# A change to a kernel

A Trainium2 kernel in raw Bass. Each change is traced through the code before it is run; then its result is given, and at the end why.

## The inputs

From the reference program:

~~~python
kernel_name = 'mk_adaln_d2_jaxref_r8_0a8568'
~~~

The reference program's inputs, by name, type and shape:

~~~text
L0_attn_x: float32 [8, 512, 128]
L0_attn_ddlerp_w: float32 [128, 128]
L0_attn_mix_r: float32 [128]
L0_attn_mix_k: float32 [128]
L0_attn_mix_v: float32 [128]
L0_attn_mix_g: float32 [128]
L0_attn_mix_w: float32 [128]
L0_attn_r_w: float32 [128, 128]
L0_attn_k_w: float32 [128, 128]
L0_attn_v_w: float32 [128, 128]
L0_attn_g_w: float32 [128, 128]
L0_attn_w_w: float32 [128, 128]
L0_attn_out_w: float32 [128, 128]
L0_attn_gn_weight: float32 [128]
L0_attn_gn_bias: float32 [128]
L0_ffn_ln_scale: float32 [128]
L0_ffn_ln_bias: float32 [128]
L0_ffn_gate_w: float32 [8, 128]
L0_ffn_Wg: float32 [8, 128, 256]
L0_ffn_Wu: float32 [8, 128, 256]
L0_ffn_Wd: float32 [8, 256, 128]
L0_ffn_sWg: float32 [128, 256]
L0_ffn_sWu: float32 [128, 256]
L0_ffn_sWd: float32 [256, 128]
L0_c: float32 [8, 128]
L0_wmod: float32 [128, 768]
L1_attn_pos_emb: float32 [1024, 128]
L1_attn_global_memory: float32 [1, 64, 128]
L1_attn_conv_w: float32 [128, 128, 4]
L1_attn_conv_b: float32 [128]
L1_attn_gate_w: float32 [256, 128]
L1_attn_gate_b: float32 [128]
L1_attn_out_w: float32 [128, 128]
L1_attn_out_b: float32 [128]
L1_ffn_Wgate: float32 [128, 8]
L1_ffn_bgate: float32 [8]
L1_ffn_W1: float32 [8, 128, 256]
L1_ffn_b1: float32 [8, 256]
L1_ffn_W2: float32 [8, 128, 256]
L1_ffn_b2: float32 [8, 256]
L1_ffn_Wg: float32 [8, 256, 256]
L1_ffn_bg: float32 [8, 256]
L1_ffn_Wl: float32 [8, 256, 256]
L1_ffn_bl: float32 [8, 256]
L1_ffn_W3: float32 [8, 256, 128]
L1_ffn_b3: float32 [8, 128]
L1_c: float32 [8, 128]
L1_wmod: float32 [128, 768]
~~~

## The kernel

This version passes the check below. Parts that the changes do not touch are left out, as marked.

~~~python
from contextlib import ExitStack
import concourse.bass as bass
from concourse import mybir
F32 = mybir.dt.float32
I32 = mybir.dt.int32
U32 = mybir.dt.uint32
ALU = mybir.AluOpType
ACT = mybir.ActivationFunctionType
AX = mybir.AxisListType.X
P = 128
NB, T = 8, 512
NT = T // P
H, DH = 16, 8
E, F = 8, 256
FC = F // P
# ... lines 16 to 18 left out
NHG = H // HG
CAP = NB * T + P
MAXB = 2 * NB * T // P + E
YPAD = 2 * NB * T
ROW = P + 2
# ... lines 24 to 38 left out
def build(nc, io):
    nc.disable_value_cache = True
    with ExitStack() as ctx:
# ... lines 42 to 52 left out
        b12 = sb("b12", [P, E, 2 * F])
        wrep = b12[:, 0:4, :].rearrange("p a n -> p (a n)").rearrange("p (i j n) -> p i j n", i=2, j=DH)
# ... lines 55 to 61 left out
        gatetmp = sb("gatetmp", [P, E])
        rbias = sb("rbias", [P, 2, E])
        wsh = sb("wsh", [P, 2 * F])
        wshd = sb("wshd", [P, FC, P])
        w0uv = sb("w0uv", [P, E, 2 * F])
        w0d = sb("w0d", [P, E, FC, P])
        w12 = sb("w12", [P, E, 2 * F])
        wgl = sb("wgl", [P, E, FC, 2 * F])
        w1d = sb("w1d", [P, E, FC, P])
        bgl = w0uv
        b3 = w0d[:, 0:4, :, :].rearrange("p a c n -> p (a c) n")
        posT = sb("posT", [P, T])
        convw = sb("convw", [P, 4, P])
        gwT = sb("gwT", [P, 2, P])
        wo1 = sb("wo1", [P, P])
        outb = sb("outb", [1, P])
        ones1 = sb("ones1", [1, P])
        gtT = sb("gtT", [P, 2 * G])
        x = sb("x", [P, NT, P])
        X = x[:, :, :]
        xh = sb("xh", [P, NT, P])
        hh = sb("hh", [P, 2, T])
        acc, h2T = hh[:, 0, :].rearrange("p (t d) -> p t d", t=NT), hh[:, 1, :]
        pay = sb("pay", [P, 2, NT, ROW])
        h2 = pay[:, 0, :, 0:P]
        stats, mv = sb("stats", [P, NT, 6]), sb("mv", [P, NT, 2])
        veps, rstd = sb("veps", [P, NT]), sb("rstd", [P, NT])
        nhalf = sb("nhalf", [P, NT])
        hT = sb("hT", [P, T + 1])
        rows = sb("rows", [P, 12, T])
        dT, tT, eT, aT_, bT_, xr, xv, kS, dec, gs, tg, y1 = (rows[:, i, :] for i in range(12))
        gm = [w0uv[:, 4 * i:4 * i + 4, :].rearrange("p a (c k) -> p (a c) k", k=2 * G) for i in range(2)]
        w0d_rows = w0d[:, :, :, :].rearrange("p a c n -> p (a c n)").rearrange("p (a n) -> p a n", n=T)
        lgT = [rows[:, 3:5, :], w0d_rows[:, 0:2, :]]
        oT = w0d_rows[:, 2, :]
        xhf = w0d_rows[:, 3, :].rearrange("p (t d) -> p t d", t=NT)
        h2T1 = rows[:, 8, :]
        xTs = [hT[:, 1:T + 1], wsh[:, :]]
        xf = wa0[:, 0:NT, :]
        statsf, mvf = sb("statsf", [P, NT, 6]), sb("mvf", [P, NT, 2])
        vepsf, rstdf = sb("vepsf", [P, NT]), sb("rstdf", [P, NT])
        mgb = wa0[:, NT, :]
        eT2 = rows[:, 9:11, :].rearrange("p a (c k) -> p a c k", c=HG)
        region = sb("region", [P, H, T])
        xm = [region[:, 8 * i:8 * i + 8, :].rearrange("p a (c k) -> p (a c) k", k=2 * P) for i in range(2)]
        yin = rows[:, 6:8, :].rearrange("p a n -> p (a n)").rearrange("p (t k d) -> p t k d", t=NT, k=2)
        mods = region[0:NB, 0:4, :].rearrange("b (l x) n -> b l x n", l=2)[:, :, 0, :].rearrange("b l (k d) -> b l k d", k=4)
        msg, mab = region[0:NB, 8:10, :].rearrange("b l (k d) -> b l k d", k=4), region[0:NB, 10:12, :].rearrange("b l (k d) -> b l k d", k=4)
        wmod = region[:, 12:15, :].rearrange("p a t -> p (a t)").rearrange("p (l n) -> p l n", l=2)
        lnb_bc = region[:, 15, 0:P]
        kv, st, rS, pr = (region[:, 2 * i:2 * i + 2, :] for i in range(4))
        late = wgl[:, :, :, :].rearrange("p e c n -> p (e c) n")
        xrs, xvs = (xr, late[:, 0, :]), (xv, late[:, 1, :])
        kSs, decs = (kS, late[:, 2, :]), (dec, late[:, 3, :])
        gss = (gs, late[:, 4, :])
        sq, accS = late[:, 5, :], late[:, 6, :]
        xa, xha, xd, on = (late[:, i, :].rearrange("p (t d) -> p t d", t=NT) for i in range(7, 11))
        mgd = late[:, 11, 0:P]
        s_sb = late[:, 12:14, :]
        a_sb = late[:, 14:16, :]
        xins = (sb("xin", [P, 2, HB, ROW])[:, :, :, :],
                region[:, 5:8, :].rearrange("p a n -> p (a n)")[:, 0:2 * HB * ROW].rearrange("p (h k n) -> p h k n", h=2, k=HB))
        bxT = rows[:, 0:2, :]
        bS = rows[:, 2:6, :]
        bZ = rows[:, 6:8, :].rearrange("p a (c n) -> p (a c) n", c=2)
        bT = rows[:, 8:10, :].rearrange("p a (c n) -> p (a c) n", c=2)
        bO = rows[:, 10:12, :].rearrange("p a (c n) -> p (a c) n", c=2)
        bG = region[:, 0:2, :].rearrange("p a (c n) -> p (a c) n", c=2)
        bYs = tuple(r.rearrange("p h (k d) -> p h k d", k=HB) for r in (region[:, 2:4, :], hh[:, :, :]))
        bYb = region[:, 4, :].rearrange("p (k d) -> p k d", k=HB)
        gnr = sb("gnr", [P, 3, NT * H])
        owg = sb("owg", [P, P])
        obg = sb("obg", [1, P])
        lg = sb("lg", [P, NT, E])
        srt, ex = sb("srt", [P, NT, E]), sb("ex", [P, NT, E])
        idx = sb("idx", [P, NT, E], U32)
        idxf = sb("idxf", [P, NT, E])
        rsm = sb("rsm", [P, 6, NT])
        oh = sb("oh", [P, 2, NT, E])
        msum = sb("msum", [P, NT, E])
        base = sb("base", [P, NT + 1, E])
        pos = sb("pos", [P, NT, E])
        slotf = sb("slotf", [P, 2, NT])
        slot = sb("slot", [P, 2, NT], U32)
        dcur = sb("dcur", [P, 2, NT])
        tnb = sb("tnb", [1, 3, E])
        tnbi = sb("tnbi", [1, E], I32)
        tcmp = region[0:1, 6:8, :].rearrange("p a n -> p (a n)")[:, 0:MAXB * E].rearrange("p (j e) -> p j e", e=E)
        tf = sb("tf", [1, 4, MAXB])
        tab = sb("tab", [1, 2, MAXB], I32)
        padrow = sb("padrow", [1, E], I32)
        vaug = [sb(f"vaug{i}", [P, NT, H, DH + 1]) for i in range(2)]
        gaug = [sb(f"gaug{i}", [P, H, DH + 1]) for i in range(2)]
        eG = hh[:, :, :].rearrange("p a (h k) -> p a h k", h=HG)
        eL = sb("eL", [P, 2, HG, P])[:, :, :, :]
        eS = (eG, eL)
# ... lines 158 to 164 stand in the diff
                 "b_uv b_su b_a b_y b_acc b_x c_x0 st_x0 st_x1 st_xf load_f load_k load_bias load_a load_b0 load_d st_a a_ac f_x pad load_b "
                 "m_tab q_m q_p q_f scattered pay_free copied "
                 "c_xh1 c_tr c_hT c_xT c_conv c_comp c_gaug_t c_gaug c_gm c_xm c_va_t c_va "
                 "c_S c_mx c_sub c_exp c_tr2 c_ev c_pv c_rec c_nrm c_ntr c_nev c_gate c_tm c_dl c_mix c_oT c_owg "
                 "c_proj c_x c_xh2 c_h2p c_h2T c_lg r1 r1d r1x r1t r1w "
                 "c_h2").split()
        M_NAMES = "ld00 ld01 ld10 ld11 sc00 sc01 sc10 sc11 tin xT up s z tz zT dn s2 g o to oT out yb y".split()
        names += [f"load_y{b}" for b in range(NB // 2)]
        names += ["m_" + n for n in M_NAMES]
        class Semaphores(dict):
            def __missing__(self, name):
                assert name in names, name
                self[name] = sem(name)
                return self[name]
        S = Semaphores()
        R_STEPS = (19, 18)
        ROUTE_BANK = (6, 2)
        block = ctx.enter_context(nc.Block())
        def bc(ap, n, axis):
            ap = ap.unsqueeze(axis)
            shape = list(ap.shape)
            shape[axis] = n
            return ap.to_broadcast(shape)
# ... lines 188 to 194 stand in the diff
                 (w12[:, :, :], io["w12"]), (w1d[:, :, :, :], io["w1d"]),
                 (io["slots"][E * CAP:E * CAP + E * P, :], io["padrows"][E * P:2 * E * P, :])]
        rows_of = lambda ap: ap.rearrange("b (t p) d -> b p t d", p=P)
        xsrc, xres = rows_of(io["x"]), rows_of(io["xres"])
        yres = io["y"][0:YPAD, :].rearrange("(b t p k) d -> b p t k d", b=NB, t=NT, k=2)
        xall = region[:, NB:2 * NB, :].rearrange("p b (t d) -> p b t d", t=NT)
        gball = w0d[:, 4:8, :, :].rearrange("p a c n -> p (a c) n")
        yall = wgl[:, :, :, :].rearrange("p b c (t d) -> p b (c t d)", d=P).rearrange("p b (t k d) -> p b t k d", t=NT, k=2)
        xout = io["out"].rearrange("b (t p) d -> b p t d", p=P)
        SCAT = 2 * NT * 16
        TAB_STEPS, Q_STEPS, MOD_STEPS = 17, 12, 6
        SCALE = float(DH) ** -0.5
        NU = NT * 2 * NHG
        STEP_OF, total_steps = {}, 0
        for u in range(NU):
            total_steps += 1 if (u // NHG) % 2 == 0 else 2
            STEP_OF[u] = total_steps
        def score_bank(u):
            return (0, 1, 7)[u % NU % 3]
        def steps(b, u):
            return b * total_steps + STEP_OF[u] if u >= 0 else (b - 1) * total_steps + STEP_OF[u + NU]
        def attention_rows(eng, front, step):
            front(0, 0)
            step(0, 0, True, False, True)
            with eng.Fori(0, NB // 2 - 1) as g:
                step(g * 2 + 1, 1, True, True, True)
                step(g * 2 + 2, 0, True, True, True)
            step(NB - 1, 1, True, True, False)
            step(NB, 0, False, True, False)
        def passes(eng, l, body):
            with eng.Fori(0, PASSES // 2) as i:
                body(i * 2 + l * PASSES, i, 0, False)
                body(i * 2 + (l * PASSES + 1), i, 1, False)
            body((l + 1) * PASSES - 1, PASSES // 2, 0, True)
        def experts_of(engine, l, g):
            n = (g - l * PASSES) * 2 * HB
            ap = tab[0:1, 1, n:n + 2 * HB] if isinstance(n, int) else tab[0:1, 1, bass.ds(n, 2 * HB)]
            return nc.values_load_multi_w_load_instructions(ap, engines=[engine], min_val=0, max_val=E - 1)[1]
        def uses(l, i, p):
            return i + l * ((PASSES + 1) // 2 - p)
        def blk(ap, l, g, h, k):
            n = (g - l * PASSES) * 2 * HB + h * HB + k
            return ap[:, n:n + 1] if isinstance(n, int) else ap[:, bass.ds(n, 1)]
        TICKS = 2 * DH
        def recurrent_rows(eng, front, step):
            front(0, 0)
            step(0, 0, True, False, True, False)
            step(1, 1, True, True, True, False)
            step(2, 0, True, True, True, True)
            with eng.Fori(1, NB // 2 - 1) as g:
                step(g * 2 + 1, 1, True, True, True, True)
                step(g * 2 + 2, 0, True, True, True, True)
            step(NB - 1, 1, True, True, False, True)
            step(NB, 0, False, True, False, True)
            step(NB + 1, 1, False, False, False, True)
        def settled(eng):
            eng.sem_inc(S["settled"], 1)
        def pad_rows(eng, engine, e0):
            rows_ = nc.values_load_multi_w_load_instructions(padrow[0:1, e0:e0 + E // 2], engines=[engine], min_val=0,
                                                             max_val=(E - 1) * CAP + NB * T)[1]
            for e in range(e0, e0 + E // 2):
                eng.dma_start(io["slots"][bass.ds(rows_[e - e0], P), :], io["padrows"][e * P:(e + 1) * P, :]).then_inc(S["pad"], 16)
        @block.sync
# ... lines 258 to 270 stand in the diff
                sp.wait_ge(S["pad"], (l + 1) * E * 16)
                def load_half(g, p, h):
                    n = (g - l * PASSES) * 2 * HB + h * HB
                    ap = tab[0:1, 0, n:n + HB] if isinstance(n, int) else tab[0:1, 0, bass.ds(n, HB)]
                    r = nc.values_load_multi_w_load_instructions(ap, engines=[mybir.EngineType.SP], min_val=0,
                                                                 max_val=E * CAP + (E - 1) * P)[1]
                    for k in range(HB):
                        sp.dma_start(xins[p][:, h, k, :], io["slots"][bass.ds(r[k], P), :]).then_inc(S[f"m_ld{p}{h}"], 16)
                def load_next(g, i, p):
                    for h in range(2):
                        sp.wait_ge(S[f"m_sc{p}{h}"], uses(l, i, p) * 16 * HB)
                        settled(sp)
                        load_half(g, p, h)
                for p in range(2):
# ... lines 285 to 291 stand in the diff
                load_next((l + 1) * PASSES - 1, PASSES // 2, 0)
            def all_scattered(l):
                for p in range(2):
                    for h in range(2):
                        sp.wait_ge(S[f"m_sc{p}{h}"], uses(l + 1, 0, p) * 16 * HB)
            def one(ap, b):
                return ap[b:b + 1] if isinstance(b, int) else ap[bass.ds(b, 1)]
# ... lines 299 to 305 stand in the diff
                    settled(sp)
                    load_a(i + 1)
                if prev2:
                    sp.dma_start(xd, one(xres, i - 2).squeeze(0)).then_inc(S["load_d"], 16)
                    sp.dma_start(mgd, one(io["mods"][0, :, M_GB * P:(M_GB + 1) * P], i - 2).squeeze(0).partition_broadcast(P)).then_inc(S["load_d"], 16)
                if prev:
                    sp.dma_start(X, one(xsrc, i - 1).squeeze(0)).then_inc(S["load_b0"], 16)
                    sp.dma_start(mrow[:, :, :].rearrange("p k d -> p (k d)"),
                                 one(io["mods"][0, :, :], i - 1).squeeze(0).partition_broadcast(P)).then_inc(S["load_b0"], 16)
                if prev2:
                    sp.wait_ge(S["b_x"], (i - 2) * 2 + 2)
                    settled(sp)
                    sp.dma_start(one(xres, i - 2).squeeze(0), xd).then_inc(S["st_x0"], 16)
                    sp.wait_ge(S["st_x0"], (i - 2) * 16 + 16)
                    settled(sp)
                if prev:
                    sp.wait_ge(S["a_h2"], (i - 1) * 2 + 2)
                    settled(sp)
                    sp.dma_start(one(xres, i - 1).squeeze(0), X).then_inc(S["st_a"], 16)
# ... lines 325 to 333 stand in the diff
                sp.dma_start(yin, one(yres, b).squeeze(0)).then_inc(S["load_f"], 16)
                sp.dma_start(mgb, one(io["mods"][0, :, M_GB * P:(M_GB + 1) * P], b).squeeze(0).partition_broadcast(P)).then_inc(S["load_f"], 16)
            def store_front(b):
                sp.wait_ge(S["c_x0"], b * 3 + 3)
                settled(sp)
                sp.dma_start(one(xres, b).squeeze(0), xf).then_inc(S["st_xf"], 16)
                sp.wait_ge(S["st_xf"], b * 16 + 16)
                settled(sp)
            def front(b, p):
                load_front(b)
                store_front(b)
            def step(i, p, units, prev, nxt):
                if nxt:
                    sp.wait_ge(S["c_xh1"], i * NT + NT)
                    settled(sp)
                    load_front(i + 1)
                if prev:
                    sp.dma_start(X, one(xres, i - 1).squeeze(0)).then_inc(S["load_k"], 16)
                    sp.dma_start(mrow[:, :, :].rearrange("p k d -> p (k d)"),
                                 one(io["mods"][1, :, :], i - 1).squeeze(0).partition_broadcast(P)).then_inc(S["load_k"], 16)
                if nxt:
                    store_front(i + 1)
                if prev:
                    sp.wait_ge(S["c_h2"], (i - 1) * 2 + 2)
                    settled(sp)
                    sp.dma_start(one(xres, i - 1).squeeze(0), X).then_inc(S["st_x1"], 16)
                    sp.wait_ge(S["st_x1"], (i - 1) * 16 + 16)
# ... lines 361 to 367 stand in the diff
            for b in range(NB):
                sp.dma_start(yall[:, b, :, :, :], yres[b]).then_inc(S[f"load_y{b // 2}"], 16)
            for b in range(NB):
                sp.wait_ge(S["f_x"], b * 3 + 3)
                sp.dma_start(xout[b], xall[:, b, :, :]).then_inc(S["stored"], 16)
            sp.wait_ge(S["stored"], NB * 16)
        Xf = X.rearrange("p t d -> p (t d)")
        @block.vector
        def _(v):
            V = nc.vector
            def ln_stats(src, s, b, stats=stats, mv=mv):
                for t in range(NT):
                    V.bn_stats(stats[:, t, :], src[:, t, :]).then_inc(S[s], 1)
                v.wait_ge(S[s], b * 8 + 4)
                settled(v)
                for t in range(NT):
                    V.bn_aggr(mv[:, t, :], stats[:, t, :]).then_inc(S[s], 1)
                v.wait_ge(S[s], b * 8 + 8)
            def router(layer, b, eps, half):
                s = S[f"r{layer}"]
                n = [0]
                def link(ins, wait=True):
                    n[0] += 1
                    ins.then_inc(s, 1)
                    if wait:
                        v.wait_ge(s, b * R_STEPS[layer] + n[0])
                if half == 1:
                    n[0] = R_STEPS[layer] - 6
                    weights(layer, b, eps, link)
                    assert n[0] == R_STEPS[layer], n[0]
                    return
                ps = bank[ROUTE_BANK[layer]][:, 0:NT * E].rearrange("p (t e) -> p t e", e=E)
                v.wait_ge(S["a_lg" if layer == 0 else "c_lg"], b + 1)
                if layer == 0:
                    v.wait_ge(S["a_rs3"], 2 * b + 2)
                    link(V.tensor_tensor(lg[:, :, :], ps, bc(rstd[:, :], E, 2), ALU.mult))
                    link(V.tensor_tensor(lg[:, :, :], lg[:, :, :], bc(rbias[:, 0, :], NT, 1), ALU.add))
                else:
                    link(V.tensor_tensor(lg[:, :, :], ps, bc(rbias[:, 1, :], NT, 1), ALU.add))
                settled(v)
                for t in range(NT):
                    link(V.max(srt[:, t, :], lg[:, t, :]), wait=t == NT - 1)
                settled(v)
# ... lines 411 to 449 left out
            def start_counts():
                V.tensor_copy(base[:, 0, :], consts[:, C_BASE:C_BASE + E]).then_inc(S["prep_q"], 1)
                V.tensor_copy(dcur[:, :, :].rearrange("p k t -> p (k t)"), consts[:, C_DST:C_DST + 2 * NT]).then_inc(S["prep_q"], 1)
# ... lines 453 to 464 left out
                link(V.tensor_scalar(tnbi[:, :], nbf, P - 1.0, None, ALU.add))
                link(V.tensor_scalar(tnbi[:, :], tnbi[:, :], 7, None, ALU.logical_shift_right))
                link(V.tensor_copy(nbf, tnbi[:, :]))
                link(V.memset(one, 1.0))
                link(V.tensor_tensor_scan(out=cum, data0=one, data1=nbf, initial=0.0, op0=ALU.mult, op1=ALU.add))
                link(V.tensor_tensor(tcmp, bc(blk, E, 2), bc(cum, MAXB, 1), ALU.is_ge))
                link(V.tensor_reduce(ej, tcmp, axis=AX, op=ALU.add))
                link(V.tensor_tensor(tcmp, tcmp, bc(nbf, MAXB, 1), ALU.mult))
                link(V.tensor_reduce(sj, tcmp, axis=AX, op=ALU.add))
                link(V.tensor_tensor(sj, blk, sj, ALU.subtract))
                link(V.tensor_scalar(sj, sj, float(P), None, ALU.mult))
                link(V.scalar_tensor_tensor(out=rj, in0=ej, scalar=float(CAP), in1=sj, op0=ALU.mult, op1=ALU.add))
                link(V.tensor_scalar(mj, ej, E - 1.0, None, ALU.min))
                link(V.tensor_copy(tab[:, 0, :], rj))
                link(V.tensor_copy(tab[:, 1, :], mj))
                assert n[0] == TAB_STEPS
            def experts(l):
                def m(x):
                    return S["m_" + x]
                def first(h):
                    for k in range(HB):
                        n = g * 2 * HB + h * HB + k
                        if l == 1:
                            v.wait_ge(m("up"), n + 1)
                            V.tensor_tensor(bS[:, k, :], bank[k][:, :], b12[:, bass.ds(ex_of[h][k], 1), :].squeeze(1), ALU.add).then_inc(m("s"), 1)
                            v.wait_ge(m("s"), n - L1 + 1)
                            V.tensor_tensor(bZ[:, k, :], bS[:, k, 0:F], bS[:, k, F:2 * F], ALU.mult).then_inc(m("z"), 1)
                        else:
                            v.wait_ge(m("g"), n + 1)
                            V.tensor_tensor(bZ[:, k, :], bG[:, k, :], bank[k][:, F:2 * F], ALU.mult).then_inc(m("z"), 1)
                def second(h):
                    v.wait_ge(S["load_bias"], 32)
                    for k in range(HB + 1):
                        n = g * 2 * HB + h * HB + k
                        if k < HB:
                            v.wait_ge(m("dn"), n - L1 + 1)
                            V.tensor_tensor(bS[:, k, :], bank[k][:, :], bgl[:, bass.ds(ex_of[h][k], 1), :].squeeze(1), ALU.add).then_inc(m("s2"), 1)
                        if k:
                            v.wait_ge(m("g"), n)
                            V.tensor_tensor(bO[:, k - 1, :], bG[:, k - 1, :], bS[:, k - 1, F:2 * F], ALU.mult).then_inc(m("o"), 1)
                def last(h):
                    for k in range(HB):
                        n = g * 2 * HB + h * HB + k
# ... lines 508 to 513 stand in the diff
                def body(g_, i, p, last_):
                    nonlocal g, ex_of
                    g = g_
                    if l == 0:
                        first(0)
                        first(1)
                    else:
                        ex = experts_of(mybir.EngineType.DVE, l, g)
                        ex_of = (ex[:HB], ex[HB:])
                        first(0)
                        second(0)
                        first(1)
                        last(0)
                        second(1)
                        last(1)
                g = ex_of = None
                passes(v, l, body)
            def add_experts(b, sem_, X, gate, yin=yin):
                y = yin[:, :, 0, :]
                V.tensor_tensor(y, y, yin[:, :, 1, :], ALU.add).then_inc(S[sem_], 1)
                v.wait_ge(S[sem_], 3 * b + 1)
                V.tensor_tensor(y, y, bc(gate, NT, 1), ALU.mult).then_inc(S[sem_], 1)
                v.wait_ge(S[sem_], 3 * b + 2)
                V.tensor_tensor(X, X, y, ALU.add).then_inc(S[sem_], 1)
                v.wait_ge(S[sem_], 3 * b + 3)
            v.wait_ge(S["load_w"], 16 * len(loads))
            V.memset(nhalf[:, :], -0.5).then_inc(S["prep_v"], 1)
            V.memset(ones1[:, :], 1.0).then_inc(S["prep_v"], 1)
            V.memset(hT[:, 0:1], 0.0).then_inc(S["prep_v"], 1)
            for i in range(2):
                V.memset(vaug[i][:, :, :, :], 1.0).then_inc(S["prep_v"], 1)
                V.memset(gaug[i][:, :, :], 1.0).then_inc(S["prep_v"], 1)
            for i, (w, m) in enumerate(((W_K, V_MIXK), (W_G, V_MIXG), (W_W, V_MIXW))):
                V.tensor_scalar(wmix[:, i, :], wa0[:, w, :], vecs[:, m:m + 1], None, ALU.mult).then_inc(S["prep_v"], 1)
            for i, w in enumerate((W_R, W_V)):
                for j in range(DH):
                    src = wa0[:, w, :].rearrange("p (h c) -> p h c", c=DH)[:, :, j]
                    V.tensor_copy(wrep[:, i, j, :].rearrange("p (h c) -> p h c", c=DH), bc(src, DH, 2)).then_inc(S["prep_v"], 1)
            V.tensor_scalar(gnv[:, 0:2], vecs[:, V_GNW:V_GNB + 1], 0.5, None, ALU.mult).then_inc(S["prep_v"], 1)
            V.tensor_scalar(gnv[:, 2:3], vecs[:, V_GATEB:V_GATEB + 1], 0.5, None, ALU.mult).then_inc(S["prep_v"], 1)
            V.tensor_copy(lnb_bc, vecs[:, V_LNB:V_LNB + 1].to_broadcast([P, P])).then_inc(S["prep_v"], 1)
            V.tensor_scalar(gatetmp[:, :], gate0[:, :], vecs[:, V_LNS:V_LNS + 1], None, ALU.mult).then_inc(S["prep_v"], 1)
            start_counts()
            v.wait_ge(S["small_mm"], 1)
            V.tensor_tensor(gatec[:, 0, :], gatetmp[:, :], bank[7][:, 0:E], ALU.subtract).then_inc(S["small_ev"], 1)
            V.tensor_copy(rbias[:, 0, :], bank[7][:, E:2 * E]).then_inc(S["small_ev"], 1)
            mT = bank[7][:, 64:64 + 8 * NB].rearrange("p (l k b) -> p l k b", l=2, k=4)
            V.tensor_copy(modT[:, :, 0:4:2, :], mT[:, :, 0:4:2, :]).then_inc(S["small_ev"], 1)
            V.tensor_scalar(modT[:, :, 1:4:2, :], mT[:, :, 1:4:2, :], 1.0, None, ALU.add).then_inc(S["small_ev"], 1)
            for l in range(2):
                v.wait_ge(S["mod_mm"], l + 1)
                V.tensor_copy(mods[:, l, :, :], bank[l][0:NB, :].rearrange("b (k d) -> b k d", k=4)).then_inc(S["mod_ev"], 1)
            v.wait_ge(S["mod_ev"], 2)
            V.tensor_scalar(mods[:, :, M_CB, :], mods[:, :, M_CB, :], 1.0, None, ALU.add).then_inc(S["mod_done"], 1)
            v.wait_ge(S["mod_done"], 1)
            V.tensor_scalar(msg, mods, 0.0, 2.0, ALU.is_ge, ALU.mult).then_inc(S["mod_done"], 1)
            V.scalar_tensor_tensor(out=mab, in0=mods, scalar=-1.0, in1=mods, op0=ALU.mult, op1=ALU.max).then_inc(S["mod_done"], 1)
            v.wait_ge(S["mod_done"], 3)
            V.tensor_scalar(mab, mab, 0.25, None, ALU.max).then_inc(S["mod_done"], 1)
            v.wait_ge(S["mod_done"], 4)
            for k in (M_GA, M_GB):
                V.scalar_tensor_tensor(out=mods[:, :, k, :], in0=msg[:, :, k, :], scalar=-1.0, in1=mab[:, :, k, :], op0=ALU.add,
                                       op1=ALU.mult).then_inc(S["mod_done"], 1)
            v.wait_ge(S["mod_done"], MOD_STEPS)
            v.wait_ge(S["prep_q"], 2)
            def stats_first(b):
                v.wait_ge(S["load_a"], 16 * b + 16)
                ln_stats(xa, "ln1_st", b, statsf, mvf)
# ... lines 582 to 607 left out
                V.tensor_tensor(kv[:, j % 2, :], kSs[p], bank[3][:, :], ALU.mult).then_inc(S["a_kv"], 1)
# ... lines 609 to 711 left out
            v.wait_ge(S["prep_q"], 4)
# ... lines 713 to 725 left out
            def unit_max(b, u):
                src = (u // NHG) % 2
                ps = bank[score_bank(u)][:, :].rearrange("p (h k) -> p h k", h=HG)
                v.wait_ge(S["c_S"], b * NU + u + 1)
                if src == 0:
# ... lines 731 to 734 left out
            def less_max(b, u, first):
                src = (u // NHG) % 2
                ps = bank[score_bank(u)][:, :].rearrange("p (h k) -> p h k", h=HG)
                parts = [(0, P, 0, P)] if src == 0 else [(0, WIN, 0, WIN), (WIN, P, WIN, P)]
                v.wait_ge(S["c_mx"], steps(b, u))
                last = max(w for w in range(-NU, u) if (w % NU // NHG) % 2 == src and w % 2 == u % 2)
                if last >= 0 or not first:
                    v.wait_ge(S["c_tr2"], b * NU + last + 1)
                for (p0, p1, k0, k1) in parts:
                    V.tensor_tensor(eS[src][p0:p1, u % 2, :, k0:k1], ps[p0:p1, :, k0:k1],
# ... lines 745 to 817 left out
            V.memset(eL, 0.0).then_inc(S["prep_v"], 1)
            v.wait_ge(S["prep_v"], 31)
# ... lines 820 to 822 left out
            v.wait_ge(S["load_x"], 16 * (1 + NB))
# ... lines 824 to 827 left out
        def _(p):
            G_ = nc.gpsimd
            def ln_scale(s_stats, s_rs, b, veps=veps, mv=mv, rstd=rstd):
                p.wait_ge(S[s_stats], 8 * b + 8)
                settled(p)
# ... lines 833 to 836 left out
            def normalise(s_xh, b, xh=xh, x=x, mv=mv, rstd=rstd):
                for t in range(NT):
                    if t == 0:
                        settled(p)
                    G_.tensor_scalar(xh[:, t, :], x[:, t, :], mv[:, t, 0:1], rstd[:, t:t + 1], ALU.subtract,
                                     ALU.mult).then_inc(S[s_xh], 1)
            def scatter(l, b, k):
# ... lines 844 to 848 left out
                settled(p)
                for t in range(NT):
                    p.indirect_dma_start(io["slots"], bass.IndirectOffsetOnAxis(ap=slot[:, k, t:t + 1], axis=0),
# ... lines 852 to 855 left out
            def results(l):
                def body(g, i, par, last):
                    for h in range(2):
                        for k in range(HB):
                            p.wait_ge(S["m_y"], g * 2 * HB + h * HB + k + 2)
                            settled(p)
                            p.indirect_dma_start(io["y"], bass.IndirectOffsetOnAxis(ap=xins[par][:, h, k, P + 1:P + 2].bitcast(U32), axis=0),
                                                 bYs[par][:, h, k, :], None).then_inc(S[f"m_sc{par}{h}"], 16)
                passes(p, l, body)
            p.wait_ge(S["mod_done"], MOD_STEPS)
            p.sem_inc(S["pay_free"], 1)
            def norm_first(b):
                ln_scale("ln1_st", "ln1_rs", b, vepsf, mvf, rstdf)
                normalise("a_xh1", b, xha, xa, mvf, rstdf)
            def decay(b, p_):
                p.wait_ge(S["a_tz"], b + 1)
                settled(p)
# ... lines 873 to 913 left out
            def local_keys(b, q, half):
                p.wait_ge(S["c_xT"], b + 1)
                settled(p)
# ... lines 917 to 952 left out
        def _(a):
            A = nc.scalar
            a.wait_ge(S["load_w"], 16 * len(loads))
            for l in range(2):
                A.activation(siluc[:, l, :], cT[:, l, :], ACT.Silu).then_inc(S["silu_c"], 1)
            a.wait_ge(S["small_ev"], 4)
            a.wait_ge(S["prep_v"], 30)
# ... lines 960 to 1032 left out
            def experts(l):
# ... lines 1034 to 1050 left out
                def weigh(h, k):
# ... lines 1052 to 1055 left out
                    src = bank[7][:, k * P:(k + 1) * P] if l == 0 else bYb[:, k, :]
                    A.activation(bY[:, h, k, :], src, ACT.Copy, scale=xin[:, h, k, P:P + 1]).then_inc(m("y"), 1)
# ... lines 1058 to 1121 left out
            def exps(b, u):
                src = (u // NHG) % 2
                parts = [(0, P, 0, P)] if src == 0 else [(0, WIN, 0, WIN), (WIN, P, WIN, P)]
                a.wait_ge(S["c_sub"], steps(b, u))
                for (p0, p1, k0, k1) in parts:
                    e_ = eS[src][p0:p1, u % 2, :, k0:k1]
# ... lines 1128 to 1182 left out
        def _(t_):
# ... lines 1184 to 1186 left out
            def transposes(out_bank, src):
                for t in range(NT):
                    ins = nc.tensor.transpose(out_bank[:, tile(t)], src[:, t, :], ident)
                return ins
            def project(out, src, layer):
                for t in range(NT):
                    ins = M(out[:, tile(t)], src[:, tile(t)], owg[:, :], start=True, stop=layer == 0)
# ... lines 1194 to 1205 left out
            t_.wait_ge(S["load_w"], 16 * len(loads))
            t_.wait_ge(S["prep_v"], 30)
            t_.wait_ge(S["silu_c"], 2)
# ... lines 1209 to 1214 left out
            ins.then_inc(S["small_mm"], 1)
            for l in range(2):
                M(bank[l][0:NB, 0:3 * P], siluc[:, l, :], wmod[:, l, 2 * P:5 * P], start=True, stop=True)
                M(bank[l][0:NB, 3 * P:4 * P], siluc[:, l, :], wmod[:, l, 5 * P:6 * P], start=True, stop=True).then_inc(S["mod_mm"], 1)
            t_.wait_ge(S["mod_done"], MOD_STEPS)
            t_.wait_ge(S["small_ev"], 4)
# ... lines 1221 to 1259 left out
            def up(b, c):
                M(bank[(0, 2)[c]][:, :], wsh[:, tile(c)], h2T, start=True, stop=True)
                M(bank[(1, 5)[c]][:, :], wsh[:, F + c * P:F + (c + 1) * P], h2T, start=True, stop=True).then_inc(S["b_uv"], 1)
            def step(i, p, units, prev, nxt, prev2):
                a, b, c, q = i + 1, i - 1, i - 2, 1 - p
                for t in range(TICKS):
# ... lines 1266 to 1272 left out
                    if prev2:
# ... lines 1274 to 1283 left out
                        if t == 4:
                            t_.wait_ge(S["q_f"], (c + 1) * Q_STEPS)
                            t_.wait_ge(S["b_a"], c * FC + FC)
                            for k in range(NT):
                                for f in range(FC):
                                    ins = M(bank[6][:, tile(k)], a_sb[:, f, tile(k)], wshd[:, f, :], start=f == 0, stop=f == FC - 1)
# ... lines 1290 to 1315 left out
            def experts(l):
                def m(x):
                    return S["m_" + x]
                def num(h, k):
                    return g * 2 * HB + h * HB + k
                def inputs_T(h):
                    q = par ^ (h // 2)
                    x_ = xins[q]
                    t_.wait_ge(m(f"ld{q}{h % 2}"), (uses(l, i + (h // 2) * par, q) + 1) * 16 * HB)
                    for k in range(HB):
                        ins = nc.tensor.transpose(bank[4][:, tile(k)], x_[:, h % 2, k, 0:P], ident)
                    ins.then_inc(m("tin"), 1)
                def up(h, k):
                    if k == 0:
                        if h == 0:
                            ex = experts_of(mybir.EngineType.PE, l, g)
                            ex_of[0], ex_of[1] = ex[:HB], ex[HB:]
                        t_.wait_ge(m("xT"), 2 * g + h + 1)
                    w = (w0uv if l == 0 else w12)[:, bass.ds(ex_of[h][k], 1), :].squeeze(1)
                    if h and l == 0:
                        t_.wait_ge(m("z"), num(h, k) - HB + 1)
                    if h and l == 1:
                        t_.wait_ge(m("s2"), num(h, k) - L1 - HB + 1)
                    M(bank[k][:, :], bxT[:, h, tile(k)], w, start=True, stop=True).then_inc(m("up"), 1)
                def turn(h, k, src, s_in, s_out, s_free):
                    n = num(h, k) - (L1 if s_in == "o" else 0)
                    t_.wait_ge(m(s_in), n + 1)
                    if k >= 2:
                        t_.wait_ge(m(s_free), n - 1)
                    for c in range(FC):
                        ins = nc.tensor.transpose(bank[5 + k % 2][:, tile(c)], src[:, k, tile(c)], ident)
                    ins.then_inc(m(s_out), 1)
                def second(h, k):
                    t_.wait_ge(m("zT"), num(h, k) + 1)
                    for c in range(FC):
                        ins = M(bank[k][:, :], bT[:, k, tile(c)], wgl[:, bass.ds(ex_of[h][k], 1), c, :].squeeze(1), start=c == 0, stop=c == FC - 1)
                    ins.then_inc(m("dn"), 1)
                def out(h, k):
                    t_.wait_ge(m("zT" if l == 0 else "oT"), num(h, k) - l * L1 + 1)
                    if k == 0:
                        t_.wait_ge(m("y" if l == 0 else "yb"), num(h, 0) - l * L1 + 1)
                    w = w0d if l == 0 else w1d
                    for c in range(FC):
# ... lines 1359 to 1364 stand in the diff
                def z_turn(*hk):
                    for h, k in hk:
                        turn(h, k, bZ, "z", "tz", "zT")
                def body(g_, i_, p, last):
                    nonlocal g, i, par
                    g, i, par = g_, i_, p
                    if l == 0:
                        ups(0)
                        inputs_T(1)
                        z_turn((0, 0), (0, 1))
                        out(0, 0)
                        z_turn((0, 2))
                        up(1, 0)
                        out(0, 1)
                        z_turn((0, 3))
                        up(1, 1)
                        out(0, 2)
                        up(1, 2)
                        out(0, 3)
                        up(1, 3)
                        if not last:
                            inputs_T(2)
                        z_turn((1, 0), (1, 1))
                        out(1, 0)
                        z_turn((1, 2))
                        out(1, 1)
                        z_turn((1, 3))
                        out(1, 2)
                        out(1, 3)
                    else:
                        def middle(h):
                            z_turn((h, 0), (h, 1))
                            second(h, 0)
                            z_turn((h, 2))
                            second(h, 1)
                            z_turn((h, 3))
                            second(h, 2)
                            second(h, 3)
                        def end(h):
                            turn(h, 0, bO, "o", "to", "oT")
                            turn(h, 1, bO, "o", "to", "oT")
                            out(h, 0)
                            turn(h, 2, bO, "o", "to", "oT")
# ... lines 1408 to 1440 left out
            def scores(b, p, u, first):
                t, src, hg = u // (2 * NHG), (u // NHG) % 2, u % NHG
# ... lines 1443 to 1446 left out
                if src == 0:
# ... lines 1448 to 1455 left out
            def turn(b, u, first):
                src = (u // NHG) % 2
# ... lines 1458 to 1460 left out
                for h in range(HG):
                    ins = nc.tensor.transpose(bank[3 + u % 2][:, tile(h)], eS[src][:, u % 2, h, :], ident)
                ins.then_inc(S["c_tr2"], 1)
            def values(b, p, u):
                t, src, hg = u // (2 * NHG), (u // NHG) % 2, u % NHG
                t_.wait_ge(S["c_ev"], b * NU + u + 1)
                for h in range(HG):
                    head = hg * HG + h
                    o = (src * H + head) * (DH + 1)
                    val = gaug[p][:, head, :] if src == 0 else vaug[p][:, t, head, :]
# ... lines 1471 to 1535 left out
def kernel(**inputs):
# ... lines 1537 to 1566 left out
    ins["wsh"] = C(np.concatenate([v["L0_ffn_sWg"], v["L0_ffn_sWu"]], axis=1))
    ins["wshd"] = C(v["L0_ffn_sWd"].reshape(FC, P, P).transpose(1, 0, 2))
    ins["w0uv"] = C(np.concatenate([v["L0_ffn_Wg"], v["L0_ffn_Wu"]], axis=2).transpose(1, 0, 2))
    ins["w0d"] = C(v["L0_ffn_Wd"].reshape(E, FC, P, P).transpose(2, 0, 1, 3))
    ins["w12"] = C(np.concatenate([v["L1_ffn_W1"], v["L1_ffn_W2"]], axis=2).transpose(1, 0, 2))
    ins["wgl"] = C(np.concatenate([v["L1_ffn_Wg"], v["L1_ffn_Wl"]], axis=2).reshape(E, FC, P, 2 * F).transpose(2, 0, 1, 3))
    ins["w1d"] = C(v["L1_ffn_W3"].reshape(E, FC, P, P).transpose(2, 0, 1, 3))
    ins["b12"] = C(np.concatenate([v["L1_ffn_b1"], v["L1_ffn_b2"]], axis=1))
    ins["bgl"] = C(np.concatenate([v["L1_ffn_bg"], v["L1_ffn_bl"]], axis=1))
    ins["b3"] = C(v["L1_ffn_b3"])
# ... lines 1577 to 1583 left out
    io = {n: nc.dram_tensor("in_" + n, a.shape, F32, kind="ExternalInput").ap() for n, a in ins.items()}
    io["out"] = nc.dram_tensor("out_x", (NB, T, P), F32, kind="ExternalOutput").ap()
    io["xres"] = nc.dram_tensor("xres", (NB, T, P), F32, kind="Internal").ap()
    io["mods"] = nc.dram_tensor("mods", (2, NB, 4 * P), F32, kind="Internal").ap()
    io["slots"] = nc.dram_tensor("slots", (E * CAP + E * P, ROW), F32, kind="Internal").ap()
    io["y"] = nc.dram_tensor("y", (YPAD + 2 * E * P, P), F32, kind="Internal").ap()
    build(nc, io)
    r = run_bass_kernel_spmd(nc, [{"in_" + n: a for n, a in ins.items()}], core_ids=[0])
    return r.results[0]["out_x"]
~~~

## The check

Each version is built for the chip and then run in the instruction-level simulator with its race detector on. The run must end, and the outputs must be finite and agree with the reference within bounds. A version can fail by a data race, a semaphore race, a deadlock, NaN or inf, wrong values, a read of memory that it has not written, or a refusal by the build. The simulator fills memory that was never written with NaN and refuses most reads of bytes that still belong to an earlier tile.

## Change 1, to the kernel above

~~~diff
--- before.py
+++ after.py
@@ -158,7 +158,7 @@
         mx = sb("mx", [P, 4, HG])
         pvn = y1[:, 0:2 * P].rearrange("p (s h c) -> p s h c", s=2, h=H)
         rec = sb("rec", [P, 2, H])
-        names = ("settled prep_q load_w load_x stored silu_c mod_mm mod_ev mod_done mod_st load_m prep_p prep_v small_mm small_ev "
+        names = ("settled prep_q load_w load_w2 load_x stored silu_c mod_mm mod_ev mod_done mod_st load_m prep_p prep_v small_mm small_ev "
                  "ln1_st ln1_rs a_xh1 a_tr a_hT a_d a_dd a_t1 a_t2 a_e a_A a_B a_xr a_xv a_k a_kS a_z a_tz a_dec a_g "
                  "a_tg a_gs a_vrep a_rrep a_kv a_scan a_rS a_pr a_acc a_sq a_gn a_on a_onT a_y1 a_owg a_y a_proj a_x "
                  "ln2_st ln2_rs a_xh2 a_h2 a_st3 a_rs3 a_h2p a_h2T a_lg r0 r_sorted r_exp "
@@ -188,7 +188,8 @@
         loads = [(consts[:, :], io["consts"]), (vecs[:, :], io["vecs"]), (cT[:, :, :], io["cT"]),
                  (wmod[:, :, :], io["wmod"]), (wa0[:, :, :], io["wa0"]), (gate0[:, :], io["gate0"]),
                  (gatec[:, 1, :], io["gate1"]), (rbias[:, 1, :], io["bgate"].partition_broadcast(P)),
-                 (wsh[:, :], io["wsh"]), (wshd[:, :, :], io["wshd"]), (w0uv[:, :, :], io["w0uv"]),
+                 (wsh[:, :], io["wsh"]), (wshd[:, :, :], io["wshd"])]
+        loads_later = [(w0uv[:, :, :], io["w0uv"]),
                  (w0d[:, :, :, :], io["w0d"]),
                  (posT[:, :], io["posT"]), (convw[:, :, :], io["convw"]), (gtT[:, G:2 * G], io["gmT"]),
                  (gwT[:, :, :], io["gwT"]), (wo1[:, :], io["wo1"]), (outb[:, :], io["outb"]),
@@ -258,13 +259,16 @@
         def _(sp):
             for dst, src in loads:
                 sp.dma_start(dst, src).then_inc(S["load_w"], 16)
+            sp.dma_start(xa, xsrc[0]).then_inc(S["load_a"], 16)
+            for dst, src in loads_later:
+                sp.dma_start(dst, src).then_inc(S["load_w2"], 16)
             sp.wait_ge(S["mod_done"], MOD_STEPS)
             sp.dma_start(io["mods"].rearrange("l b n -> b l n"), mods.rearrange("b l k d -> b l (k d)")).then_inc(S["mod_st"], 16)
             sp.wait_ge(S["mod_st"], 16)
             def load_mods(l, b):
                 sp.dma_start(mrow[:, :, :].rearrange("p k d -> p (k d)"),
                              io["mods"][l, bass.ds(b, 1), :].squeeze(0).partition_broadcast(P)).then_inc(S["load_m"], 16)
-            def blocks(l, then=()):
+            def blocks(l, loaded, then):
                 sp.wait_ge(S["m_tab"], (l + 1) * TAB_STEPS)
                 pad_rows(sp, mybir.EngineType.SP, 0)
                 sp.wait_ge(S["scattered"], (l + 1) * NB * SCAT)
@@ -285,7 +289,7 @@
                     for h in range(2):
                         load_half(l * PASSES + p, p, h)
                 for n, (dst, src) in enumerate(then):
-                    sp.dma_start(dst, src).then_inc(S["load_bias" if n < 2 else "load_x"], 16)
+                    sp.dma_start(dst, src).then_inc(S[loaded if n < 2 else "load_x"], 16)
                 with sp.Fori(1, PASSES // 2) as i:
                     load_next(i * 2 + l * PASSES, i, 0)
                     load_next(i * 2 + (l * PASSES + 1), i, 1)
@@ -299,7 +303,7 @@
             def load_a(b):
                 sp.dma_start(xa, one(xsrc, b).squeeze(0)).then_inc(S["load_a"], 16)
             def front(b, p):
-                load_a(b)
+                pass
             def step(i, p, units, prev, nxt, prev2):
                 if nxt:
                     sp.wait_ge(S["a_xh1"], i * NT + NT)
@@ -325,9 +329,7 @@
                     sp.wait_ge(S["st_a"], (i - 1) * 16 + 16)
                     settled(sp)
             recurrent_rows(sp, front, step)
-            sp.dma_start(wgl[:, :, :, :], io["wgl"]).then_inc(S["load_b"], 16)
-            sp.dma_start(b12[:, :, :], io["b12"].partition_broadcast(P)).then_inc(S["load_b"], 16)
-            blocks(0)
+            blocks(0, "load_b", [(wgl[:, :, :, :], io["wgl"]), (b12[:, :, :], io["b12"].partition_broadcast(P))])
             all_scattered(0)
             def load_front(b):
                 sp.dma_start(xf, one(xres, b).squeeze(0)).then_inc(S["load_f"], 16)
@@ -361,7 +363,7 @@
                     settled(sp)
             attention_rows(sp, front, step)
             sp.wait_ge(S["q_f"], 2 * NB * Q_STEPS)
-            blocks(1, [(bgl[:, :, :], io["bgl"].partition_broadcast(P)), (b3, io["b3"].partition_broadcast(P)),
+            blocks(1, "load_bias", [(bgl[:, :, :], io["bgl"].partition_broadcast(P)), (b3, io["b3"].partition_broadcast(P)),
                        (gball, io["mods"][1, :, M_GB * P:(M_GB + 1) * P].partition_broadcast(P))]
                       + [(xall[:, b, :, :], xres[b]) for b in range(NB)])
             all_scattered(1)
@@ -508,6 +510,7 @@
                         v.wait_ge(m("out"), g * 2 * HB + (h + 1) * HB)
                         V.tensor_tensor(bYb[:, k, :], bank[7][:, k * P:(k + 1) * P], b3[:, bass.ds(ex_of[h][k], 1), :].squeeze(1), ALU.add).then_inc(m("yb"), 1)
                 v.wait_ge(m("tab"), (l + 1) * TAB_STEPS)
+                v.wait_ge(S["load_w2"], 16 * len(loads_later))
                 if l == 1:
                     v.wait_ge(S["load_b"], 32)
                     v.sem_inc(m("yb"), 1)
@@ -1359,6 +1362,7 @@
                         ins = M(bank[7][:, tile(k)], bT[:, k, tile(c)], w[:, bass.ds(ex_of[h][k], 1), c, :].squeeze(1), start=c == 0, stop=c == FC - 1)
                     ins.then_inc(m("out"), 1)
                 t_.wait_ge(S["m_tab"], (l + 1) * TAB_STEPS)
+                t_.wait_ge(S["load_w2"], 16 * len(loads_later))
                 def ups(h):
                     for k in range(HB):
                         up(h, k)
~~~

### Trace

**Step 1. Hunks in order.**
- `names` gains `load_w2`, a new semaphore.
- `loads` is cut after `wshd` (10 entries). `loads_later` holds w0uv, w0d, posT, convw, gtT upper half, gwT, wo1, outb, w12, w1d and the pad rows of `io["slots"]` (11 entries).
- SP issues `xa <- xsrc[0]` on `load_a` between the two lists; the later list counts on `load_w2`.
- `blocks` takes `loaded` and `then`; the first two `then` entries count on `loaded`.
- `front` of the recurrent phase becomes `pass`.
- The `wgl` and `b12` loads move into `blocks(0, "load_b", ...)`; `blocks(1, "load_bias", ...)` keeps its list.
- DVE and PE `experts` each gain a wait on `load_w2` for all 11 entries.

**Step 2. Names and counts.** `Semaphores.__missing__` asserts membership, and `load_w2` is listed. The listed names come to roughly 160, and `__missing__` takes a semaphore only for those that the code uses. `load_w` now reaches 10·16 = 160, and the three printed waits use `16 * len(loads)`, which is 160. `load_w2` reaches 11·16 = 176, and both new waits ask for 176. Each is the full total, so no partial engine completion of one DMA can stand in for another. That matters because the Trainium skill's DMA page warns that DMAs sharing a semaphore can pass an intermediate count.

**Step 3. Do the early readers only touch `loads`?** DVE setup after `load_w` reads wa0 (wmix, wrep), vecs, gate0 and consts, all in the first ten. ACT reads cT for Silu. PE reads `siluc` and `wmod`. DVE's `rbias[:, 0, :]` and `gatec[:, 0, :]` come from bank 7. PE lines 1209 to 1214 are left out; their results land in bank 7 and are consumed as gate and modulation terms, whose sources gate0, vecs and wmod are in `loads`. No printed setup line reads a later buffer.

**Step 4. Recurrent phase.** The shared expert reads `wsh` (`up`) and `wshd` (`a_sb` matmul), both early. Do any recurrent buffers alias a later destination? w0uv carries `gm` and `bgl`; w0d carries `lgT[1]`, `oT`, `xhf`, `b3` and `gball`. By the semaphore families those are used with the `c_` attention or layer 1, and w0uv/w0d must in any case survive the recurrent phase for `experts(0)`. The recurrent scratch sits in `rows`, `region`, `late` (wgl), `b12`, `hh` and buffers of its own such as `hT`, `xh` and `pay`, and none of those is a `loads_later` destination. So the in-flight later loads meet no scratch write in the printed lines.

**Step 5. The early `xa` load.** `xa` is `late[:, 7, :]`, inside wgl. wgl is loaded only in `blocks(0)`. The old `front(0, 0)` issued the same transfer after `mod_st`; the reader `stats_first(0)` waits `load_a` at 16. `load_a(1)` in `step(0, ...)` waits `a_xh1` at NT first, so the next increment comes after the first reached 16 and was consumed. `xsrc[0]` has the shape of `one(xsrc, 0).squeeze(0)`. `front` had no other call in it, so `pass` loses nothing, and `recurrent_rows` calls it only once.

**Step 6. Expert weights in layer 0.** PE `up` reads w0uv and `out` reads w0d. The inserted `t_.wait_ge(S["load_w2"], ...)` stands beside the `m_tab` wait, before `body` runs. DVE layer 0 reads only banks and bG, and writes bZ. In layer 1 PE reads w12 and w1d, later on the same queue; the repeated wait is already met.

**Step 7. Attention readers: posT, convw, gwT, wo1, outb, gtT.** PE and DVE have waited 176 in `experts(0)`. Are ACT and Pool covered? Pool's `results(0)` waits `m_y`, ACT increments `m_y` from bank 7, and that bank is written by PE `out` after PE's wait. ACT's expert work likewise consumes PE products. Program order on each engine then puts their attention work after `load_w2`. ACT lines 960 to 1032 and the Pool attention lines are partly left out; nothing printed reads these buffers before then.

**Step 8. The DRAM pad rows.** `loads_later` writes `slots[E*CAP : E*CAP + E*P]`. SP never waits on `load_w2`, and same-queue issue does not order one DMA's read after another's write. Formerly `mod_done` implied all loads had landed. So which SP reads reach those rows?
- `pad_rows` writes reach at most row (E−1)·CAP + NB·T + P = E·CAP, exclusive; disjoint. Scatter destinations are token slots in the experts' ranges, likewise below E·CAP.
- `load_half` reads row rj = ej·CAP + sj·P. The pad region needs ej = E, which happens only when j is at or past the block total. The 2·NB·T = 8192 assignments fill at least 64 blocks of 128, so only j = 64..71 can reach it (MAXB = 64 + 8 = 72).
- The four fetched at once before any `m_sc` wait are passes 0 and 1, with HB = 4 giving j = 0..15: real blocks only.
- A pass covers 8 blocks, so j = 64..71 is pass 8, the final `load_next` on p = 0.

**Step 9. Is pass 8 ordered after the pad write?** `load_next` waits `m_sc00` and `m_sc01` at `uses * 16 * HB`. Those increments belong to Pool's indirect DMAs, issued after `m_y`; `m_y` follows PE `out`; PE passed its `load_w2` wait of 176 first. The chain load_w2 → PE → ACT → Pool DMA → SP therefore closes the access without a direct SP wait. Middle passes read real rows and have the same chain. The declared maximum E·CAP + (E−1)·P covers the pads, but the simulator executes actual registers. That the passing code lets `pad_rows` run before the `scattered` wait also indicates that the detector judges by actual rows rather than the whole tensor.

**Step 10. The moved wgl and b12 loads.** They were issued right after `recurrent_rows`; now they follow `m_tab`, `scattered`, `pad` and the first four loads. Readers of `late` and `wrep` are thus even further back. The consumer in DVE layer 1 waits `load_b` at 32, the two DMAs' full total. PE `second` reads wgl only after `zT`, which descends from DVE's `z` after that wait. The queue does not block on these loads, so `load_next` proceeds and there is no cycle.

**Step 11. `blocks(1)`.** `loaded` is `load_bias` for n = 0 and 1; DVE waits 32. Nine entries, gball plus eight xall, give `load_x` 16·9, matching `16 * (1 + NB)`. In `blocks(0)` only n < 2 exists, so `load_x` is untouched.

**Step 12. Deadlock check.** DVE and PE wait on `load_w2`, raised by DMAs that SP issues before its first wait. Neither wait depends on later work.

**Step 13. Weighing.** No fault follows from the printed lines. The riskiest new access is SP's read of the pad rows in pass 8, closed by `sp.wait_ge(S[f"m_sc{p}{h}"], uses(l, i, p) * 16 * HB)` reaching back to PE's `load_w2` wait. What remains is an early reader of a later buffer in the left-out lines. The forecast is a pass.

Verdict before the run: it passes the check (chance of passing: 85 in 100).

### Result

The version failed with a data race.

~~~text
RaceCondition: Single-core race (core 0)
WRITE(region) without proper synchronization with prior op READ(region) that updates mod_st to 16, but this WRITE only waited on mod_st >= 0. The prior op is SDMA packets on HWDGE queue of SP (qSPDynamicHW) engines 0,1,2,3,4,5,6,7 (#22 on engine 0).
Prior Instruction I-75 :  SP DMACopy wait:S[mod_done]>=6 out=[dt.float32@mods_set:[[512, 8], [4096, 2], [1, 512]]] in=[dt.float32@region_set:[[8192, 8], [1024, 2], [1, 512]]] queue=qSPDynamicHW mode=Copy oob_is_err=True cce_op=AluOpType.bypass single_packet=False ant_dge_precooked=True  update:S[mod_st]+=16
Current Instruction I-2188 : DVE TensorTensor wait:S[a_vrep]>=1 out=[dt.float32@region_set:[[8192, 128], [1, 512]]] in=[dt.float32@rows_set+3584:[[6144, 128], [1, 512]], dt.float32@bank3_set:[[512, 128], [1, 512]]] op=AluOpType.mult  update:S[a_kv]++1
~~~

## Trying a fix

The message sets the mods store of SP (I-75), which reads `region` rows 0 and 2 on partitions 0 to 7 and raises `mod_st` to 16, against the DVE product (I-2188) into `kv[:, j % 2, :]`, `region` row 0. DVE waits only for `a_vrep` there. Before the change, `load_a(0)` was issued after `sp.wait_ge(S["mod_st"], 16)`, so the `load_a` wait in `stats_first(0)` also showed that the store had finished. The added `sp.dma_start(xa, xsrc[0])` precedes the store and removes that link. Block 0 needs an order between the store and the first reuse of the `region` rows that it reads. A DVE wait before `stats_first` supplies it for `kv`, for `st` over row 2, and for work on other engines that follows `ln1_st`; the early load stays.

~~~diff
--- before.py
+++ after.py
@@ -580,4 +580,5 @@
             v.wait_ge(S["mod_done"], MOD_STEPS)
             v.wait_ge(S["prep_q"], 2)
+            v.wait_ge(S["mod_st"], 16)
             def stats_first(b):
                 v.wait_ge(S["load_a"], 16 * b + 16)
~~~

`mod_st` receives a single 16, so the wait covers the whole read of `region`. The store needs only `mod_done` at 6, whose increments DVE issues earlier, so no cycle forms. No buffer or semaphore is added. The remaining risk is a second race that this one hid, likely in left-out attention or setup lines that touch a `loads_later` buffer, or in the pad rows of `slots`. Those appear less likely than a pass. Chance of passing: 83 in 100.

The patched version passed the check.

The run confirms the missing order; the patched version was not run on a chip. The wait cures the fault but orders more than the overlap in `region` needs: block 0's `bn_stats` on `xa`, which touch no `region`, now follow the store too. That gives up part of the overlap the early load allowed. The wait could instead stand just before the `kv` product in its own function; that placement was not run. That the writes to `st` and the other engines' first uses of `region` also follow the wait rests on left-out lines and on the passing run.

## Why change 1 failed

The Trainium skill's DMA page gives the deciding rule: once a DMA's full completion count has arrived, its data has landed. An engine that waits for that count, or for something ordered after it, may then overwrite the source. SP's wait on `mod_st` had protected the store's source, and the `xa` load issued after that wait passed the order on to DVE. A load issued before the store says nothing about the store.

A chip could be harmed by the failing version. The store queues behind the `loads_later` DMAs, over 6 MiB, on the same SP rings, so its read can come late and pick up `kv` values. Whether it would lose is not run.

The trace in hindsight. Step 5 is where it went wrong: "The old `front(0, 0)` issued the same transfer after `mod_st`". That sentence is true, but the step named the removed order and then checked only the `load_a` count, its reader's wait, the shape of the transfer, and what `front` held and how often it is called. What `load_a` had implied for DVE was never asked. Step 4 compared the recurrent scratch, `region` included, only with `loads_later` destinations, not with the source of the pending `mods` store. The two printed alias lines, `mods = region[0:NB, 0:4, :]...` and `kv, st, rS, pr = (region[:, 2 * i:2 * i + 2, :] ...)`, with the `kv` write, showed the clash. No printed DVE line of the failing version waits on `mod_st`; the patched version adds one.

So Step 5's "`pass` loses nothing" and Step 13's "No fault follows from the printed lines" were false as well. So was Step 13's claim that what remained was an early reader of a later buffer in the left-out lines: the fault was an early writer of the store's source, in a printed line. Step 8 did the right kind of check, for `mod_done` and the pad rows alone. Step 9 leans on the passing code for its remark about the detector; its semaphore chain does not need that remark.

To carry over. When a load is issued ahead of a wait on its queue, list every engine that was ordered behind that wait only through the load's semaphore. Then compare those engines' writes with the buffers, aliases included, that the awaited DMA reads or writes, and their reads with the buffers that it writes. Each overlap needs some other order.
